# Order of the attention score matmuls and the previous batch's down projection in the first steps of a round, on the tensor and vector engines

A Trainium2 kernel in raw Bass, reviewed for correctness before it was run.

## The reference

~~~python
import numpy as np
import jax
import jax.numpy as jnp
def _softmax(x, axis=-1):
    return jax.nn.softmax(x, axis=axis)
def _gelu(x):
    return jax.nn.gelu(x, approximate=True)
def _silu(x):
    return jax.nn.silu(x)
def _sigmoid(x):
    return jax.nn.sigmoid(x)
def _layernorm(x, axis=-1, eps=1e-05):
    m = jnp.mean(x, axis=axis, keepdims=True)
    v = jnp.var(x, axis=axis, keepdims=True)
    return (x - m) / jnp.sqrt(v + eps)
def _scatter_add(tgt, idx, src, axis=0):
    return tgt.at[idx].add(src)
def _segment_sum(src, seg, n):
    return jax.ops.segment_sum(src, seg, n)
kernel_name = 'mk_seq_preln_d1_jaxref_r4_102af7'
def setup_inputs(seed: int=0):
    np.random.seed(seed)
    _w = jnp.asarray
    def _L0_attn_setup():
        import jax, jax.numpy as jnp
        import numpy as np
        EMB = 256
        HEADS = 16
        HEAD_DIM = EMB // HEADS
        BLOCK = 64
        N_GLOBAL = 4
        WINDOW = 128
        ROPE_BASE = 10000.0
        def rotate_half(x):
            x1 = x[..., ::2]
            x2 = x[..., 1::2]
            return jnp.stack((-x2, x1), axis=-1).reshape(x.shape)
        def rope_cos_sin(seq_len, dtype=jnp.float32):
            inv_freq = 1.0 / ROPE_BASE ** (jnp.arange(0, HEAD_DIM, 2, dtype=jnp.float32) / HEAD_DIM)
            pos = jnp.arange(seq_len, dtype=jnp.float32)
            freqs = jnp.outer(pos, inv_freq)
            emb = jnp.concatenate([freqs, freqs], -1)
            return (jnp.cos(emb)[None, None].astype(dtype), jnp.sin(emb)[None, None].astype(dtype))
        def block_mask(seq_len):
            i = jnp.arange(seq_len)[:, None]
            j = jnp.arange(seq_len)[None, :]
            blk = i // BLOCK == j // BLOCK
            glob = (i < N_GLOBAL) | (j < N_GLOBAL)
            slide = jnp.abs(i - j) <= WINDOW
            return (blk | glob | slide) & (j <= i)
        key = jax.random.key(seed)
        kx, kq, ko = jax.random.split(key, 3)
        B, S = (2, 512)
        x = jax.random.normal(kx, (B, S, EMB), jnp.float32)
        qkv_w = jax.random.normal(kq, (3 * EMB, EMB), jnp.float32) * EMB ** (-0.5)
        out_w = jax.random.normal(ko, (EMB, EMB), jnp.float32) * EMB ** (-0.5)
        return {'x': x, 'qkv_w': qkv_w, 'out_w': out_w}
    _L0_attn_in = _L0_attn_setup()
    def _L0_ffn_setup():
        import jax, jax.numpy as jnp
        import numpy as np
        D_IN, D_HID = (256, 1024)
        def _ternary(key, shape):
            return jax.random.randint(key, shape, -1, 2).astype(jnp.float32)
        def _tlin(x, w, s):
            return jnp.einsum('bsi,oi->bso', x, w) * s
        key = jax.random.key(seed)
        ks = jax.random.split(key, 12)
        inv = lambda fan: 1.0 / np.sqrt(fan).astype(np.float32)
        return {'x': jax.random.normal(ks[0], (4, 512, D_IN), dtype=jnp.float32), 'w1_w': _ternary(ks[1], (D_HID, D_IN)), 'w1_s': jax.random.uniform(ks[2], (D_HID,), dtype=jnp.float32) * inv(D_IN), 'w2_w': _ternary(ks[3], (D_HID, D_IN)), 'w2_s': jax.random.uniform(ks[4], (D_HID,), dtype=jnp.float32) * inv(D_IN), 'h1_w': _ternary(ks[5], (D_HID, D_HID)), 'h1_s': jax.random.uniform(ks[6], (D_HID,), dtype=jnp.float32) * inv(D_HID), 'h2_w': _ternary(ks[7], (D_HID, D_HID)), 'h2_s': jax.random.uniform(ks[8], (D_HID,), dtype=jnp.float32) * inv(D_HID), 'w3_w': _ternary(ks[9], (D_IN, D_HID)), 'w3_s': jax.random.uniform(ks[10], (D_IN,), dtype=jnp.float32) * inv(D_HID)}
    _L0_ffn_in = _L0_ffn_setup()
    _d = {'L0_attn_x': _L0_attn_in['x'], 'L0_attn_qkv_w': _L0_attn_in['qkv_w'], 'L0_attn_out_w': _L0_attn_in['out_w'], 'L0_ffn_w1_w': _L0_ffn_in['w1_w'], 'L0_ffn_w1_s': _L0_ffn_in['w1_s'], 'L0_ffn_w2_w': _L0_ffn_in['w2_w'], 'L0_ffn_w2_s': _L0_ffn_in['w2_s'], 'L0_ffn_h1_w': _L0_ffn_in['h1_w'], 'L0_ffn_h1_s': _L0_ffn_in['h1_s'], 'L0_ffn_h2_w': _L0_ffn_in['h2_w'], 'L0_ffn_h2_s': _L0_ffn_in['h2_s'], 'L0_ffn_w3_w': _L0_ffn_in['w3_w'], 'L0_ffn_w3_s': _L0_ffn_in['w3_s']}
    _x0 = _d['L0_attn_x']
    _d['L0_attn_x'] = jax.random.normal(jax.random.fold_in(jax.random.key(seed), 1), (8, 512, 256), dtype=_x0.dtype)
    del _x0
    return _d
def reference(L0_attn_x, L0_attn_qkv_w, L0_attn_out_w, L0_ffn_w1_w, L0_ffn_w1_s, L0_ffn_w2_w, L0_ffn_w2_s, L0_ffn_h1_w, L0_ffn_h1_s, L0_ffn_h2_w, L0_ffn_h2_s, L0_ffn_w3_w, L0_ffn_w3_s):
    def _L0_attn_ref(x, qkv_w, out_w):
        import jax, jax.numpy as jnp
        import numpy as np
        EMB = 256
        HEADS = 16
        HEAD_DIM = EMB // HEADS
        BLOCK = 64
        N_GLOBAL = 4
        WINDOW = 128
        ROPE_BASE = 10000.0
        def rotate_half(x):
            x1 = x[..., ::2]
            x2 = x[..., 1::2]
            return jnp.stack((-x2, x1), axis=-1).reshape(x.shape)
        def rope_cos_sin(seq_len, dtype=jnp.float32):
            inv_freq = 1.0 / ROPE_BASE ** (jnp.arange(0, HEAD_DIM, 2, dtype=jnp.float32) / HEAD_DIM)
            pos = jnp.arange(seq_len, dtype=jnp.float32)
            freqs = jnp.outer(pos, inv_freq)
            emb = jnp.concatenate([freqs, freqs], -1)
            return (jnp.cos(emb)[None, None].astype(dtype), jnp.sin(emb)[None, None].astype(dtype))
        def block_mask(seq_len):
            i = jnp.arange(seq_len)[:, None]
            j = jnp.arange(seq_len)[None, :]
            blk = i // BLOCK == j // BLOCK
            glob = (i < N_GLOBAL) | (j < N_GLOBAL)
            slide = jnp.abs(i - j) <= WINDOW
            return (blk | glob | slide) & (j <= i)
        B, S, E = x.shape
        scale = HEAD_DIM ** (-0.5)
        qkv = x @ qkv_w.T
        qkv = qkv.reshape(B, S, 3, HEADS, HEAD_DIM)
        qkv = jnp.transpose(qkv, (2, 0, 3, 1, 4))
        q, k, v = (qkv[0], qkv[1], qkv[2])
        cos, sin = rope_cos_sin(S, x.dtype)
        q = q * cos + rotate_half(q) * sin
        k = k * cos + rotate_half(k) * sin
        mask = block_mask(S)
        scores = jnp.einsum('bhqd,bhkd->bhqk', q, k) * scale
        scores = jnp.where(mask[None, None], scores, jnp.finfo(scores.dtype).min)
        attn = jax.nn.softmax(scores, axis=-1)
        out = jnp.einsum('bhqk,bhkd->bhqd', attn, v)
        out = jnp.transpose(out, (0, 2, 1, 3)).reshape(B, S, E)
        return out @ out_w.T
    def _L0_ffn_ref(x, w1_w, w1_s, w2_w, w2_s, h1_w, h1_s, h2_w, h2_s, w3_w, w3_s):
        import jax, jax.numpy as jnp
        import numpy as np
        D_IN, D_HID = (256, 1024)
        def _ternary(key, shape):
            return jax.random.randint(key, shape, -1, 2).astype(jnp.float32)
        def _tlin(x, w, s):
            return jnp.einsum('bsi,oi->bso', x, w) * s
        h = jax.nn.silu(_tlin(x, w1_w, w1_s)) * _tlin(x, w2_w, w2_s)
        h = jax.nn.gelu(_tlin(h, h1_w, h1_s), approximate=False)
        h = jax.nn.gelu(_tlin(h, h2_w, h2_s), approximate=False)
        return _tlin(h, w3_w, w3_s)
    x = L0_attn_x
    x = x + _L0_attn_ref(_layernorm(x, axis=-1), L0_attn_qkv_w, L0_attn_out_w)
    x = x + _L0_ffn_ref(_layernorm(x, axis=-1), L0_ffn_w1_w, L0_ffn_w1_s, L0_ffn_w2_w, L0_ffn_w2_s, L0_ffn_h1_w, L0_ffn_h1_s, L0_ffn_h2_w, L0_ffn_h2_s, L0_ffn_w3_w, L0_ffn_w3_s)
    return x
_drawn_inputs = setup_inputs
def setup_inputs(seed=0):
    import zlib
    import numpy as np
    out = dict(_drawn_inputs(seed))
    spreads = {}
    factors = {}
    for name, (base, spread) in spreads.items():
        noise = np.random.default_rng([zlib.crc32(name.encode()), seed]).standard_normal(out[name].shape)
        drawn = base * np.exp(spread * noise) if base else spread * noise
        out[name] = jnp.asarray(drawn.astype(out[name].dtype))
    for name, factor in factors.items():
        out[name] = (out[name] * factor).astype(out[name].dtype)
    return out
~~~

## The kernel before

This version passed the check below.

Parts that the change does not touch are left out, as marked.

~~~python
import concourse.bass as bass
from concourse import mybir
from contextlib import ExitStack
F32 = mybir.dt.float32
F32R = mybir.dt.float32r
U16 = mybir.dt.uint16
I32 = mybir.dt.int32
ALU = mybir.AluOpType
ACT = mybir.ActivationFunctionType
AX = mybir.AxisListType
P = 128
NB, SEQ, EMB = 8, 512, 256
HEADS, HD = 16, 16
HID = 1024
NT = SEQ // P
NF = EMB // P
NH = HID // P
HPT = P // HD
NGLOB = 4
SCALE = HD ** -0.5
LN_EPS = 1e-5
FAR_OFF = 3.0e38
UH = 4
UNITS = NT * HEADS // UH
GROUPS = HEADS // UH
LATER = UNITS - GROUPS
FAR = UNITS - 2 * GROUPS
KEYS = 2 * P
COLS = KEYS + NGLOB
SM_RING = 4
PARTS = 4
PAIRS = HEADS // 2
SPLIT_SCALE = (-SCALE, 1.0)
Q_PARTS, K_PARTS = (0, 0, 1, 1), (2, 3, 2, 3)
SAVES = PARTS
LOADS = 2 * NF
STAT_RING = 4
T_LAG, PV_LAG = 2, 3
HEADS_LAG, O_LAG, RES_LAG, APPLY_LAG, TURN_LAG, SPLIT_LAG = 7, 8, 9, 10, 11, 11
SPREAD_LAG = GROUPS + 1
STEPS = UNITS + PV_LAG
G_STEP = 2 * GROUPS - 2
W_UP, W_H1 = 0, 2 * NF * HID
W_H2 = W_H1 + NH * HID
W_DN = W_H2 + NH * HID
W_COLS = W_DN + NH * EMB
CHUNK = 2048
CHUNKS = W_COLS // CHUNK
EARLY_CHUNKS = 2
LATE_CHECK = 8
STATS_TILE, APPLY_TILE, LN1_TILE, QK_TILE = 0, 2, 5, 6
SPLIT_TILES = (8, 9, 11, 12)
HALF = SEQ // 2
GATED = 2 * NH
DEEP = 2 * NH
FFN_TILES = GATED + DEEP
HALVES = 2 * UNITS
B6_USES = 1 + 2 * NT
DOWN_BANKS = (3, 6, 3, 6)
B6_PROJECTED = (2, 4, 6, 8)
def tile_at(n, lag):
    i, rest = divmod(n - lag, GROUPS)
    return i if rest == 0 and 0 <= i < NT else None
def layer_kernel(nc, x, qkvT, outT, ffn_w, ffn_s, s3row, rope, mask, small, out):
    x_v = x.rearrange("b (t p) e -> b p t e", p=P)
    out_v = out.rearrange("b (t p) e -> b t p e", p=P)
    qk_scratch = [nc.dram_tensor(f"qk_scratch{f}", (2, PAIRS // NF, P, SEQ), F32, kind="Internal").ap()
                  for f in range(NF)]
    w_scratch = nc.dram_tensor("w_scratch", (P, W_COLS), F32, kind="Internal").ap()
    ctx = ExitStack()
    with ctx:
        def sem(name):
            return ctx.enter_context(nc.semaphore(name))
        base = (nc.sbuf_base + 31) // 32 * 32
        arena_bytes = (nc.sbuf_usable_end - base) // 32 * 32 - 64
        ctx.enter_context(nc.sbuf_tensor("arena", [P, arena_bytes // 4], F32))
# ... lines 77 to 86 left out
        W = sb("W", [P, W_COLS], F32R)
# ... lines 88 to 102 left out
        PT = sb("PT", [P, 2, 2, UH, P], at=b_at + PAIRS * (SEQ + 2 * P) * 4)
# ... lines 104 to 160 left out
        bank = [ctx.enter_context(nc.psum_tensor(f"bank{i}", [P, 512], F32)) for i in range(8)]
# ... lines 162 to 237 left out
        N_CONST = 5
        @block.sync
        def _(sp):
# ... lines 241 to 249 left out
            def save_split(b, f, kind):
                sp.wait_ge(split_done, at_round(b, 2 * NF, 2 * f + kind + 1))
                sp.nop(nofuse=True)
                if f == 0 and kind == 0 and not (isinstance(b, int) and b == 0):
                    for t in range(NT):
                        sp.wait_ge(stacked[t], at_round(b, 16 * LOADS, 0))
# ... lines 256 to 264 left out
            def load_stacks(b, t):
                if t == 0:
                    for saved in (saved for kinds in split_saved for saved in kinds):
                        sp.wait_ge(saved, at_round(b, 16 * SAVES, 16 * SAVES))
                        sp.nop(nofuse=True)
                    if not (isinstance(b, int) and b == 0):
                        sp.wait_ge(deep_done, at_round(b, DEEP, 0))
                        sp.nop(nofuse=True)
# ... lines 273 to 336 left out
        def _(pe):
# ... lines 338 to 367 left out
            def down_tile(b, t, general):
# ... lines 369 to 372 left out
                for kk in range(NH):
                    for part, h in enumerate((a_hi, a_lo)):
# ... lines 375 to 378 left out
                        mm = nc.tensor.matmul(bank[DOWN_BANKS[t]][:, 0:EMB], lhsT, rhs,
                                              start=(kk == 0 and part == 0), stop=(kk == NH - 1 and part == 1))
                mm.then_inc(down_done, 1)
            def out_projection(b, i):
                pe.wait_ge(b6_free, at_round(b, B6_USES, B6_PROJECTED[i] - 1))
                pe.wait_ge(pv_kept, at_round(b, NT, i + 1))
                for f in range(NF):
                    mm = nc.tensor.matmul(bank[6][:, 0:EMB], featT[:, f, i * P:(i + 1) * P], out_w[:, f, :],
                                          start=(f == 0), stop=(f == NF - 1))
                mm.then_inc(o_done, 1)
            def ln2_transposes(b, i):
                pe.wait_ge(b6_free, at_round(b, B6_USES, B6_PROJECTED[i]))
                pe.wait_ge(xn2_done, at_round(b, NT, i + 1))
                for f in range(NF):
                    mm = nc.tensor.transpose(bank[6][:, f * P:(f + 1) * P], xn[:, i, f * P:(f + 1) * P], ident)
                mm.then_inc(ln2_turned, 1)
            def attention(b, first, general=None):
                def global_scores():
                    pe.wait_ge(kg_done, at_round(b, 1, 1))
                    pe.wait_ge(vg_kept, at_round(b, 2, 2))
                    if not first:
                        pe.wait_ge(y_done, at_round(b, NT, 0))
                    for i in range(2):
                        for f in range(NF):
                            col = (i * NF + f) * HPT * NGLOB
                            mm = nc.tensor.matmul(bank[6][:, col:col + HPT * NGLOB],
                                                  q[:, f, (i + 2) * P:(i + 3) * P],
                                                  Kg[:, f, :, :].rearrange("p h j -> p (h j)"), start=True, stop=True)
                    mm.then_inc(g_done, 1)
                def scores(n):
                    i, g = n // GROUPS, n % GROUPS
                    if g == 0:
                        pe.wait_ge(stacked[i], at_round(b, 16 * LOADS, 16 * LOADS))
                    lo = 0 if i else P
                    for half in range(2):
                        hs = 2 * n + half
                        if hs >= 3:
                            pe.wait_ge(s_free, at_round(b, HALVES, hs - 2))
                        for c2 in range(2):
                            rows = slice(half * PARTS * HD, (half + 1) * PARTS * HD)
                            pair = g * UH // 2 + c2
                            mm = nc.tensor.matmul(bank[hs % 3][:, c2 * KEYS + lo:(c2 + 1) * KEYS],
                                                  Qs[rows, pair, i % 2, :],
                                                  Ks[rows, pair, i * P + lo - P:(i + 1) * P], start=True, stop=True)
                        mm.then_inc(s_done, 1)
                def transposes(n):
                    i = n // GROUPS
                    pe.wait_ge(exp_done, at_round(b, UNITS, n + 1))
                    if n:
                        pe.wait_ge(cur_kept, at_round(b, UNITS, n))
                    else:
                        pe.wait_ge(v_kept, at_round(b, 2 * NT, 2 * NT))
                    for c in range(UH):
                        mm = nc.tensor.transpose(bank[5][:, c * P:(c + 1) * P], unit_scores(n, P)[:, c, :], ident)
                    mm.then_inc(cur_turned, 1)
                    if i == 0:
                        return
                    m = n - GROUPS
                    if m:
                        pe.wait_ge(prev_kept, at_round(b, LATER, m))
                    for c in range(UH):
                        mm = nc.tensor.transpose(bank[4][:, c * P:(c + 1) * P], Sm[:, n % SM_RING, c, 0:P], ident)
                    mm.then_inc(prev_turned, 1)
                    if i == 1:
                        return
                    m = n - 2 * GROUPS
                    if m:
                        pe.wait_ge(glob_kept, at_round(b, FAR, m))
                    pe.wait_ge(pg_done, at_round(b, FAR, m + 1))
                    nc.tensor.transpose(bank[3][0:UH * NGLOB, 0:P], Pg[:, n % SM_RING, :], ident)\
                        .then_inc(glob_turned, 1)
                def weighted_values(n):
                    i, g = n // GROUPS, n % GROUPS
                    f = g * UH // HPT
                    pe.wait_ge(cur_kept, at_round(b, UNITS, n + 1))
                    if i:
                        pe.wait_ge(prev_kept, at_round(b, LATER, n - GROUPS + 1))
                        if i > 1:
                            pe.wait_ge(glob_kept, at_round(b, FAR, n - 2 * GROUPS + 1))
                        if g == 0:
                            pe.wait_ge(pv_kept, at_round(b, NT, i))
                    out = bank[7][:, f * P:(f + 1) * P]
                    v = (v_even, v_odd)[g % 2]
                    for side in ((1, 0) if i else (1,)):
                        for c in range(UH):
                            col = f * P + 32 * c
                            mm = nc.tensor.matmul(out[32 * c:32 * c + 32, :], v[:, i - 1 + side, col:col + 32],
                                                  PT[:, n % 2, side, c, :], start=(g % 2 == 0 and side == 1),
                                                  stop=(g % 2 == 1 and side == (0 if i == 1 else 1) and i < 2),
                                                  skip_group_check=True)
                    if i > 1:
                        mm = nc.tensor.matmul(out, Vg[:, g % 2, f * P:(f + 1) * P], PgT[:, n % 2, :],
                                              start=False, stop=(g % 2 == 1), skip_group_check=True)
                    if g == GROUPS - 1:
                        pe.wait_ge(rinv_spread, at_round(b, NT, i + 1))
                        for f in range(NF):
                            mm = nc.tensor.transpose(
                                bank[7][:, EMB + f * P:EMB + (f + 1) * P],
                                rinv_wide[:, f * HPT:(f + 1) * HPT, :].rearrange("p h d -> p (h d)"), ident)
                    mm.then_inc(pv_done, 1)
                def step(n):
                    if n < NT and not first:
                        if n == 1:
                            pe.wait_ge(vg_kept, at_round(b, 2, 2))
                        down_tile(b - 1, n, general)
                    if n < UNITS:
                        scores(n)
                    if 0 <= n - T_LAG < UNITS:
                        transposes(n - T_LAG)
                    if 0 <= n - PV_LAG < UNITS:
                        weighted_values(n - PV_LAG)
                    if (i := tile_at(n, TURN_LAG)) is not None:
                        ln2_transposes(b, i)
                    if n == G_STEP:
                        global_scores()
                    if (i := tile_at(n, O_LAG)) is not None:
                        out_projection(b, i)
                return step
            def ffn_tile(out, w_at, width, m, h_hi, h_lo, tiles, general, wait=None):
                for kk in range(tiles):
                    if wait is not None:
                        wait(kk)
                    lhsT = W[:, w_at + kk * width + m * P:w_at + kk * width + (m + 1) * P]
                    if general:
                        lhsT = lhsT.bitcast(F32)
                    for part, h in enumerate((h_hi, h_lo)):
                        rhs = h[:, kk, :].bitcast(F32) if general else h[:, kk, :]
                        mm = nc.tensor.matmul(out, lhsT, rhs, start=(kk == 0 and part == 0),
                                              stop=(kk == tiles - 1 and part == 1))
                return mm
            def gated_tile(b, s, general):
                half, m = s // NH, s % NH
                if s == 0:
                    pe.wait_ge(s_free, at_round(b, HALVES, HALVES))
                if s == 3:
                    pe.wait_ge(glob_kept, at_round(b, FAR, FAR))
                if m == 0:
                    pe.wait_ge(x2hi_done, at_round(b, NT, NT // 2 * (half + 1)))
                    pe.wait_ge(b6_free, at_round(b, B6_USES, B6_PROJECTED[NT // 2 * (half + 1) - 1] + 1))
                if s >= 4:
                    pe.wait_ge(ffn_free, at_round(b, FFN_TILES, s - 3))
                for u in range(2):
                    mm = ffn_tile(bank[s % 4][:, u * HALF:(u + 1) * HALF], W_UP + u * NF * HID, HID, m,
                                  x2_hi[:, :, half * HALF:(half + 1) * HALF],
                                  x2_lo[:, :, half * HALF:(half + 1) * HALF], NF, general)
                mm.then_inc(gated_done, 1)
            def ffn_hidden(b, general, last, step):
                between = {1: lambda: step and step(STEPS - 2),
                           2: lambda: (step and step(STEPS - 1), ln2_transposes(b, NT - 2)),
                           3: lambda: out_projection(b, NT - 1), 7: lambda: ln2_transposes(b, NT - 1)}
                for s in range(GATED):
                    if s in between:
                        between[s]()
                    gated_tile(b, s, general)
                for layer, (w_at, h_hi, h_lo) in enumerate(((W_H1, a_hi, a_lo), (W_H2, b_hi, b_lo))):
                    for m in range(NH):
                        before = GATED + NH * layer
                        pe.wait_ge(ffn_free, at_round(b, FFN_TILES, before + m - 3))
                        n = layer * NH + m
                        if n == LN1_TILE and not last:
                            ln1_transposes(b + 1)
                        if n == QK_TILE and not last:
                            qk_projection(b + 1)
                        wait = None
                        if m == 0:
                            def wait(kk, before=before):
                                if kk >= NH - 4:
                                    pe.wait_ge(ffn_free, at_round(b, FFN_TILES, before - NH + kk + 1))
                        ffn_tile(bank[m % 4][:, :], w_at, HID, m, h_hi, h_lo, NH, general, wait)\
                            .then_inc(deep_done, 1)
                if not last:
                    v_projection(b + 1)
            pe.wait_ge(consts_loaded, 16)
            ln1_transposes(0)
            pe.wait_ge(qkv_loaded, 16)
            qk_projection(0)
            pe.wait_ge(attn_loaded, 16 * N_CONST)
            v_projection(0)
            step = attention(0, True)
            for n in range(STEPS):
                step(n)
            pe.wait_ge(low_ready, 1)
            low_bits = pe.value_load(low_int[0:1, 0:1], min_val=0, max_val=1)
            def rounds(general):
                def one_round(b, last=False):
                    step = attention(b, False, general)
                    for n in range(STEPS - 2):
                        step(n)
                    ffn_hidden(b, general, last, step)
                ffn_hidden(0, general, False, None)
                with pe.Fori(1, NB - 1) as b:
                    one_round(b)
                one_round(NB - 1, last=True)
                for t in range(NT):
                    down_tile(NB - 1, t, general)
            with pe.If(low_bits):
                rounds(True)
            with pe.Else():
                rounds(False)
        @block.scalar
        def _(act):
            def keep_xnT(b):
                for f in range(NF):
                    act.wait_ge(ln1_turned, at_round(b, NF, f + 1))
                    nc.scalar.copy(featT[:, f, :], bank[4 + f][:, :]).then_inc(xnT_done, 1)
            def split_hi(b, n):
                f, kind = n // 2, n % 2
                act.wait_ge(rope_done, at_round(b, 2 * NF, n + 1))
                if f:
                    act.wait_ge(split_saved[0][kind], at_round(b, 16 * SAVES, 16 * SAVES))
                elif not (isinstance(b, int) and b == 0):
                    act.wait_ge(split_saved[1][kind], at_round(b, 16 * SAVES, 0))
                nc.scalar.activation(split[:, 2 * kind, :], (q, k)[kind][:, f, :], ACT.Copy,
# ... lines 592 to 600 left out
            def keep_x2hi(b, i):
# ... lines 602 to 605 left out
                nc.scalar.copy(x2_hi[:, :, i * P:(i + 1) * P],
                               bank[6][:, 0:EMB].rearrange("p (f q) -> p f q", f=NF)).then_inc(x2hi_done, 1)
            def attention(b, first):
                def exponentials(n):
                    i, g, r = n // GROUPS, n % GROUPS, n % STAT_RING
                    c0, c1 = (0 if i else P), (COLS if i > 1 else KEYS)
                    act.wait_ge(s_free, at_round(b, HALVES, 2 * n + 2))
                    if i > 1:
                        act.wait_ge(gs_placed, at_round(b, FAR, n - 2 * GROUPS + 1))
                    if i > 1 and g == 0:
                        act.wait_ge(rinv_done, at_round(b, NT, i - 1))
                    for c in range(UH):
# ... lines 618 to 622 left out
                def keep_prev(n):
                    act.wait_ge(prev_turned, at_round(b, LATER, n - GROUPS + 1))
                    act.wait_ge(pv_done, at_round(b, UNITS, n - 1))
                    nc.scalar.copy(PT[:, n % 2, 0, :, :].rearrange("p c q -> p (c q)"), bank[4][:, :])\
                        .then_inc(prev_kept, 1)
# ... lines 628 to 630 left out
                for n in range(STEPS):
                    if GROUPS <= n - T_LAG < UNITS:
                        keep_prev(n - T_LAG)
                    if n < UNITS:
                        exponentials(n)
                    if (i := tile_at(n, SPLIT_LAG)) is not None:
                        keep_x2hi(b, i)
                    if first and EARLY_CHUNKS <= n - LATE_CHECK < CHUNKS:
                        check_weights(n - LATE_CHECK)
            def check_weights(n):
# ... lines 641 to 645 left out
            def ffn_hidden(b, last):
# ... lines 647 to 664 left out
                for n in range(DEEP):
# ... lines 666 to 668 left out
                    s = scales[:, 2 + layer, m:m + 1]
                    if n == LN1_TILE and not last:
                        keep_xnT(b + 1)
                    act.wait_ge(deep_done, at_round(b, DEEP, n + 1))
                    nc.scalar.activation(h_hi[:, m, :], ps, ACT.Gelu, scale=s)
                    nc.scalar.activation(ps, ps, ACT.Gelu, scale=s).then_inc(gelu_done, 1)
                    if n in SPLIT_TILES and not last:
                        split_hi(b + 1, SPLIT_TILES.index(n))
                if not last:
                    keep_v(b + 1)
            keep_xnT(0)
# ... lines 680 to 693 left out
        def _(dve):
# ... lines 695 to 709 left out
                if n >= 2:
                    dve.wait_ge(rope_done, at_round(b, 2 * NF, n - 1))
                nc.vector.tensor_tensor(dst, src[:, :], cos_sin[:, 0, :], ALU.mult).then_inc(cos_done, 1)
                nc.vector.stream_shuffle(rot[:, n % 2, :], src[:, :], [p ^ 1 for p in range(32)])\
                    .then_inc(rot_done, 1)
            def split_lo(b, n):
                f, kind = n // 2, n % 2
                dve.wait_ge(qkhi_done, at_round(b, 2 * NF, n + 1))
                nc.vector.scalar_tensor_tensor(split[:, 2 * kind + 1, :], (q, k)[kind][:, f, :], SPLIT_SCALE[kind],
                                               split[:, 2 * kind, :].bitcast(F32), ALU.mult, ALU.subtract)\
                    .then_inc(split_done, 1)
            def keep_vg(b):
                dve.wait_ge(vg_done, at_round(b, 1, 1))
                for unit in range(2):
                    nc.vector.tensor_tensor(
                        Vg[:, unit, :].rearrange("p (f c d) -> p f c d", f=NF, d=HD),
                        bank[6][0:UH * NGLOB, 0:EMB].rearrange("p (f c d) -> p f c d", f=NF, d=HD),
                        vg_mask[:, unit, :].unsqueeze(1).unsqueeze(3).broadcast_to([UH * NGLOB, NF, 2 * UH, HD]),
                        ALU.mult).then_inc(vg_kept, 1)
            def global_keys(b):
                dve.wait_ge(rope_done, at_round(b, 2 * NF, 2 * NF))
                nc.vector.tensor_tensor(
                    Kg[:, :, :, :], k[:, :, 0:NGLOB].unsqueeze(2).broadcast_to([P, NF, HPT, NGLOB]),
                    headmask.unsqueeze(1).unsqueeze(3).broadcast_to([P, NF, HPT, NGLOB]), ALU.mult).then_inc(kg_done, 1)
            def finish_y(b, t):
                ps = bank[DOWN_BANKS[t]][:, 0:EMB]
                dve.wait_ge(down_done, at_round(b, NT, t + 1))
                nc.vector.tensor_tensor(ps, ps, s3[:, :], ALU.mult).then_inc(down_scaled, 1)
                dve.wait_ge(down_scaled, at_round(b, NT, t + 1))
                nc.vector.tensor_tensor(x_res[:, t, :], x_res[:, t, :], ps, ALU.add).then_inc(y_done, 1)
            def keep_heads(b, i):
                dve.wait_ge(pv_done, at_round(b, UNITS, GROUPS * (i + 1)))
                nc.vector.tensor_copy(inv_sum[:, :], bank[7][:, EMB:2 * EMB]).then_inc(inv_done, 1)
                dve.wait_ge(inv_done, at_round(b, NT, i + 1))
                nc.vector.tensor_tensor(featT[:, :, i * P:(i + 1) * P],
                                        bank[7][:, 0:EMB].rearrange("p (f q) -> p f q", f=NF),
                                        inv_sum[:, :].rearrange("p (f q) -> p f q", f=NF), ALU.mult)\
                    .then_inc(pv_kept, 1)
            def residual(b, i):
                dve.wait_ge(o_done, at_round(b, NT, i + 1))
                if i == 0 and not (isinstance(b, int) and b == 0):
                    dve.wait_ge(y_stored, at_round(b, 16 * NT, 0))
                nc.vector.tensor_tensor(x_res[:, i, :], x_in[:, i, :], bank[6][:, 0:EMB], ALU.add)\
                    .then_inc(b6_free, 1)
            def ln2_stats(b, i):
                dve.wait_ge(b6_free, at_round(b, B6_USES, B6_PROJECTED[i]))
                nc.vector.bn_stats(bn2[:, i, :], x_res[:, i, :]).then_inc(x1_done, 1)
            def ln2_moments(b, i):
                dve.wait_ge(x1_done, at_round(b, NT, i + 1))
                dve.nop(nofuse=True)
                nc.vector.bn_aggr(mv2[:, i, :], bn2[:, i, :]).then_inc(mv2_done, 1)
            def keep_x2lo(b, i):
                dve.wait_ge(x2hi_done, at_round(b, NT, i + 1))
                nc.vector.tensor_tensor(
                    x2_lo[:, :, i * P:(i + 1) * P], bank[6][:, 0:EMB].rearrange("p (f q) -> p f q", f=NF),
                    x2_hi[:, :, i * P:(i + 1) * P].bitcast(F32), ALU.subtract).then_inc(b6_free, 1)
            def attention(b, first):
                def global_scores():
                    dve.wait_ge(g_done, at_round(b, 1, 1))
                    nc.vector.tensor_copy(Gs[:, :, :, :].rearrange("p i h j -> p (i h j)"),
                                          bank[6][:, 0:2 * HEADS * NGLOB]).then_inc(b6_free, 1)
                    dve.wait_ge(b6_free, at_round(b, B6_USES, 1))
                    nc.vector.tensor_reduce(gmin[:, :, :].rearrange("p i h -> p (i h)"),
                                            Gs[:, :, :, :].rearrange("p i h j -> p (i h) j"),
                                            AX.X, ALU.min).then_inc(gs_done, 1)
                def masked_min(n):
                    i, g, r = n // GROUPS, n % GROUPS, n % STAT_RING
                    lo = 0 if i else P
                    if n >= GROUPS + SM_RING:
                        m = n - SM_RING
                        dve.wait_ge(prev_turned, at_round(b, LATER, m - GROUPS + 1))
                    elif n >= STAT_RING:
                        dve.wait_ge(exp_done, at_round(b, UNITS, n - STAT_RING + 1))
                    if n == 2 * GROUPS:
                        dve.wait_ge(gs_done, at_round(b, 1, 1))
                    for half in range(2):
                        hs = 2 * n + half
                        dve.wait_ge(s_done, at_round(b, HALVES, hs + 1))
                        dve.nop(nofuse=True)
                        for c2 in range(2):
                            c = 2 * c2 + half
                            h = g * UH + c
                            tt = nc.vector.tensor_tensor_reduce(
                                out=unit_scores(n, lo)[:, c, :], in0=bank[hs % 3][:, c2 * KEYS + lo:(c2 + 1) * KEYS],
                                in1=msk[:, int(i == 1), lo:KEYS], scale=1.0,
                                scalar=gmin[:, i - 2, h:h + 1] if i > 1 else FAR_OFF,
                                op0=ALU.add, op1=ALU.min, accum_out=smin[:, r, c:c + 1])
                        tt.then_inc(s_free, 1)
                def inverse_sums(i):
                    dve.wait_ge(exp_done, at_round(b, UNITS, GROUPS * (i + 1)))
                    if i:
                        dve.wait_ge(rinv_spread, at_round(b, NT, i))
                    nc.vector.reciprocal(rinv[:, :], rowsum[:, i % 2, :]).then_inc(rinv_done, 1)
                def keep_cur(n):
                    dve.wait_ge(cur_turned, at_round(b, UNITS, n + 1))
                    if n >= 2:
                        dve.wait_ge(pv_done, at_round(b, UNITS, n - 1))
                    nc.vector.tensor_copy(PT[:, n % 2, 1, :, :].rearrange("p c q -> p (c q)"), bank[5][:, :])\
                        .then_inc(cur_kept, 1)
                for n in range(STEPS):
                    if n < NT and not first:
                        finish_y(b - 1, n)
                    if (i := tile_at(n, HEADS_LAG)) is not None:
                        keep_heads(b, i)
                    if n < UNITS:
                        masked_min(n)
                    if (i := tile_at(n, SPLIT_LAG + 1)) is not None:
                        keep_x2lo(b, i)
                    if (i := tile_at(n, SPREAD_LAG)) is not None:
                        inverse_sums(i)
                    if (i := tile_at(n, RES_LAG)) is not None:
                        residual(b, i)
                    if 0 <= n - T_LAG < UNITS:
                        keep_cur(n - T_LAG)
                    if (i := tile_at(n, RES_LAG)) is not None:
                        ln2_stats(b, i)
                    if (i := tile_at(n, RES_LAG + 1)) is not None:
                        ln2_moments(b, i)
                    if n == G_STEP + 1:
                        global_scores()
                if first:
                    low_bits()
            def low_bits():
                dve.wait_ge(low_summed, CHUNKS)
                nc.vector.tensor_reduce(low_all[:, :], low_sum[:, :], AX.X, ALU.max).then_inc(low_found, 1)
                dve.wait_ge(low_moved, 16)
                nc.vector.tensor_reduce(low_max[:, :], low_row[:, :], AX.X, ALU.max).then_inc(low_found, 1)
                dve.wait_ge(low_found, 2)
                nc.vector.tensor_scalar(low_int[:, :], low_max[:, :], 0.0, None, ALU.is_gt).then_inc(low_ready, 1)
            def ffn_hidden(b, last):
                def up_lo(s):
                    half, m = s // NH, s % NH
                    cols = slice(half * HALF, (half + 1) * HALF)
                    dve.wait_ge(uphi_done, at_round(b, GATED, s + 1))
                    nc.vector.tensor_tensor(a_lo[:, m, cols], bank[s % 4][:, HALF:SEQ],
                                            a_hi[:, m, cols].bitcast(F32), ALU.subtract).then_inc(ffn_free, 1)
                for s in range(GATED):
                    up = bank[s % 4][:, HALF:SEQ]
                    dve.wait_ge(silu_done, at_round(b, GATED, s + 1))
                    nc.vector.scalar_tensor_tensor(up, up, scales[:, 1, s % NH:s % NH + 1], silu[:, s % 2, :],
                                                   ALU.mult, ALU.mult).then_inc(mul_done, 1)
                    if s:
                        up_lo(s - 1)
                    for at, stage, t in ((1, keep_heads, NT - 1), (1, keep_x2lo, NT - 2), (2, residual, NT - 1),
                                         (2, ln2_stats, NT - 1), (2, ln2_moments, NT - 1), (6, keep_x2lo, NT - 1)):
                        if s == at:
                            stage(b, t)
                up_lo(GATED - 1)
                for n in range(DEEP):
                    layer, m = n // NH, n % NH
                    h_hi, h_lo = ((b_hi, b_lo), (a_hi, a_lo))[layer]
                    dve.wait_ge(gelu_done, at_round(b, DEEP, n + 1))
                    nc.vector.tensor_tensor(h_lo[:, m, :], bank[m % 4][:, :], h_hi[:, m, :].bitcast(F32),
                                            ALU.subtract).then_inc(ffn_free, 1)
                    if not last:
                        for t in range(NT):
                            if n == STATS_TILE + t // 2:
                                ln1_stats(b + 1, t)
                            if n == APPLY_TILE + t // 2:
                                ln1_apply(b + 1, t)
                        if QK_TILE <= n < QK_TILE + 2 * NF:
                            rope(b + 1, n - QK_TILE)
                        if n in SPLIT_TILES:
                            split_lo(b + 1, SPLIT_TILES.index(n))
                        if n == SPLIT_TILES[-1]:
                            global_keys(b + 1)
                if not last:
                    keep_vg(b + 1)
            for t in range(NT):
                ln1_stats(0, t)
            for t in range(NT):
                ln1_apply(0, t)
            dve.wait_ge(consts_loaded, 16)
            dve.wait_ge(attn_loaded, 16 * N_CONST)
            for n in range(2 * NF):
                rope(0, n)
            for n in range(2 * NF):
                split_lo(0, n)
            global_keys(0)
            keep_vg(0)
            attention(0, True)
            ffn_hidden(0, False)
            with dve.Fori(1, NB - 1) as b:
                attention(b, False)
                ffn_hidden(b, False)
            attention(NB - 1, False)
            ffn_hidden(NB - 1, True)
            for t in range(NT):
                finish_y(NB - 1, t)
        @block.gpsimd
        def _(pool):
            def rsqrt(b, t, mv, ve, rstd, stats, ve_done, done):
                pool.wait_ge(stats, at_round(b, NT, t + 1))
                pool.nop(nofuse=True)
                nc.gpsimd.tensor_scalar(ve[:, t:t + 1], mv[:, t, 1:2], LN_EPS, None, ALU.add).then_inc(ve_done, 1)
                pool.wait_ge(ve_done, at_round(b, NT, t + 1))
                nc.gpsimd.tensor_tensor(rstd[:, t:t + 1], ve[:, t:t + 1], minus_half, ALU.pow).then_inc(done, 1)
            def ln1(b):
                for t in range(NT):
                    rsqrt(b, t, mv1, ve1, rstd1, mv1_done, ve1_done, rstd1_done)
            def rope(b):
                for n in range(2 * NF):
                    dst = (q, k)[n % 2][:, n // 2, :]
                    pool.wait_ge(rot_done, at_round(b, 2 * NF, n + 1))
                    nc.gpsimd.tensor_tensor(rot[:, n % 2, :], rot[:, n % 2, :], cos_sin[:, 1, :], ALU.mult)\
                        .then_inc(sin_done, 1)
                    pool.wait_ge(sin_done, at_round(b, 2 * NF, n + 1))
# ... lines 917 to 931 left out
            def attention(b):
                def spread_rinv(i):
                    pool.wait_ge(rinv_done, at_round(b, NT, i + 1))
                    if i:
                        pool.wait_ge(pv_done, at_round(b, UNITS, GROUPS * i))
                    pool.nop(nofuse=True)
                    nc.gpsimd.tensor_copy(rinv_wide[:, :, :],
                                          rinv[:, :].unsqueeze(2).broadcast_to([P, HEADS, HD]))\
                        .then_inc(rinv_spread, 1)
                def pack_global(n):
                    pool.wait_ge(exp_done, at_round(b, UNITS, n + 1))
                    pool.nop(nofuse=True)
                    nc.gpsimd.tensor_copy(Pg[:, n % SM_RING, :].rearrange("p (c j) -> p c j", j=NGLOB),
# ... lines 945 to 954 left out
                for n in range(STEPS):
                    if 2 * GROUPS <= n + 1 < UNITS:
                        place_global(n + 1)
                    if (i := tile_at(n, SPREAD_LAG)) is not None:
                        spread_rinv(i)
                    if 2 * GROUPS <= n - 1 < UNITS:
                        pack_global(n - 1)
                    if (t := tile_at(n, RES_LAG + 1)) is not None:
                        ln2(b, t)
                ln2(b, NT - 1)
# ... lines 965 to 977 left out
def rope_tables(np):
# ... lines 979 to 983 left out
    cos = np.tile(np.cos(emb).T, (HPT, 1))
    sin = np.tile((np.sin(emb) * sign).T, (HPT, 1))
    return np.ascontiguousarray(np.stack([cos, sin], 1).astype(np.float32))
def masks(np):
# ... lines 988 to 995 left out
    pick[:NGLOB] = np.tile(np.eye(NGLOB, dtype=np.float32), (1, UH))
# ... lines 997 to 1002 left out
def kernel(**inputs):
# ... lines 1004 to 1023 left out
    for name, a in arrays.items():
        feed[f"in_{name}"] = np.ascontiguousarray(a)
        args.append(nc.dram_tensor(f"in_{name}", a.shape, mybir.dt.from_np(a.dtype), kind="ExternalInput").ap())
    args.append(nc.dram_tensor("y", (NB, SEQ, EMB), F32, kind="ExternalOutput").ap())
# ... lines 1028 to 1031 left out
~~~

## The change

In the first four steps of each later round, the kernel interleaves the new batch's attention with the last FFN layer of the batch before. The change has TensorE issue `scores(n)` ahead of `down_tile(b - 1, n)`, and VectorE run `masked_min(n)` ahead of `finish_y(b - 1, n)`. The softmax chain of the new batch then starts earlier, and the down projection fills TensorE while VectorE and ScalarE work on the scores. The arithmetic is unchanged.

~~~diff
--- before.py
+++ after.py
@@ -476,14 +476,14 @@
                                 bank[7][:, EMB + f * P:EMB + (f + 1) * P],
                                 rinv_wide[:, f * HPT:(f + 1) * HPT, :].rearrange("p h d -> p (h d)"), ident)
                     mm.then_inc(pv_done, 1)
                 def step(n):
+                    if n < UNITS:
+                        scores(n)
                     if n < NT and not first:
                         if n == 1:
                             pe.wait_ge(vg_kept, at_round(b, 2, 2))
                         down_tile(b - 1, n, general)
-                    if n < UNITS:
-                        scores(n)
                     if 0 <= n - T_LAG < UNITS:
                         transposes(n - T_LAG)
                     if 0 <= n - PV_LAG < UNITS:
                         weighted_values(n - PV_LAG)
@@ -806,14 +806,14 @@
                         dve.wait_ge(pv_done, at_round(b, UNITS, n - 1))
                     nc.vector.tensor_copy(PT[:, n % 2, 1, :, :].rearrange("p c q -> p (c q)"), bank[5][:, :])\
                         .then_inc(cur_kept, 1)
                 for n in range(STEPS):
-                    if n < NT and not first:
-                        finish_y(b - 1, n)
                     if (i := tile_at(n, HEADS_LAG)) is not None:
                         keep_heads(b, i)
                     if n < UNITS:
                         masked_min(n)
+                    if n < NT and not first:
+                        finish_y(b - 1, n)
                     if (i := tile_at(n, SPLIT_LAG + 1)) is not None:
                         keep_x2lo(b, i)
                     if (i := tile_at(n, SPREAD_LAG)) is not None:
                         inverse_sums(i)
~~~

## The check

The check is the build for the chip, then a run in the instruction-level simulator with its race detector on. The run must end, and the outputs must be finite and agree with the reference within bounds. The ways it can end:

A. it passes
B. a data race: two accesses to the same memory (SBUF, PSUM or DRAM) that nothing orders, a PSUM bank conflict among them
C. a semaphore race: a wait that different increments can meet, or an increment or clear that is not ordered with a wait and can change what the wait sees
D. deadlock or hang: instructions wait on each other for ever, whether the build finds the cycle, the simulator stops, or the run times out
E. NaN or inf turns up in an output or on the way
F. wrong values: finite, but they differ from the reference by more than the check allows
G. a read of memory that was never written or still holds another tile's data, or an access out of bounds
H. the build refuses the kernel: no space, an operand or instruction that the hardware rules do not allow, or a check of the builder such as low-precision accumulation
I. the chip stops the program with an error

## The review, before the run

**Score banks at the round boundary (least trusted).** `scores(n)` writes `bank[hs % 3]`. Step 0 therefore writes bank 0 (hs=0) and bank 1 (hs=1). Its only bank guard is `if hs >= 3: pe.wait_ge(s_free, ...)`, so hs 0, 1 and 2 have none of their own.

The previous users of these banks are the second deep layer's tiles, in `bank[m % 4]`. Tiles n=12, 13, 14, 15 (m=4..7) use banks 0, 1, 2, 3. For each tile ScalarE rewrites the bank in place with Gelu. VectorE then reads all of it in `tensor_tensor(h_lo..., bank[m % 4][:, :], ...)` and increments `ffn_free`.

TensorE's last visible wait on that semaphore is before n=15: `before + m - 3` = 16+8+7-3 = 28 of 32. That covers the evacuations through n=11 only, so the last four are still open when the FFN ends.

The wait for all 32 has to sit in `down_tile`, whose opening lines are left out. It reads `a_lo` written at n=15 and writes bank 3. In the final round it directly follows the deep loop. In the old order `down_tile(b - 1, 0)` came first, so it also protected `scores(0)`. It now comes after.

Other paths that might order `scores(0)`:
- `stacked[0]`: the SP queue waits for the saves, and these wait for `split_done` = 4. VectorE issues that `split_lo` at n=12, after its n=12 subtract. Bank 0 is thus covered indirectly.
- `deep_done` at DEEP·b: this is TensorE's own progress and says nothing of VectorE's reads.
- `v_projection`: it very likely waits on `v_kept`, since the `Vg` product needs kept values. `keep_v` follows ScalarE's whole deep loop, so ScalarE's Gelu writes would be ordered, but not VectorE's.
- `vg_kept`, which does follow VectorE's last subtract, is waited for first at n == 1.

VectorE's n=13 read of bank 1 is therefore unordered with the hs=1 matmul into columns 128:256 and 384:512 of bank 1, in every round b >= 1. The DMA reload delay probably separates them in time, but no semaphore does. The Trainium skill's PSUM page states that TensorE writing and VectorE reading the same bank and quadrant together is a collision, and asks for semaphores guarding by bank.

`scores(1)` uses bank 2, and follows `down_tile(0)`, so it is safe. Round 0 has no preceding FFN and is safe.

**Deadlock.** `scores(1)` hs=3 needs `s_free` 1 from `masked_min(0)`, which needs only `scores(0)`. `finish_y(0)` needs `down_done` 1, issued before `scores(1)`. `scores(2)` hs=5 needs `s_free` 3, from `masked_min(1)` after `finish_y(0)`. `scores(3)` hs=7 needs `s_free` 5, from `masked_min(2)` after `finish_y(1)`. `transposes(1)` at step 3 needs `cur_kept` 1, after `finish_y(2)`, whose down tile is in step 2. No cycle appears. One would arise only if the left-out SP code waits for `y_done` before `load_stacks(b, 0)`, which is unlikely.

**Banks 3 and 6.** Down tiles keep their order. The `vg_kept` wait still precedes tile 1 in bank 6. `global_scores` still waits for all `y_done` at step 6, before global transposes reach bank 3 at step 10. Safe.

**SBUF.** `Qs`, `Ks` and `PT` appear to share the `b_hi`/`b_lo` region. The reload waits for `deep_done`, so it is safe. `masked_min(0)` still waits for `s_done`, which TensorE signals after all of the last round's transposes of `Sm`. `x_res` is updated by step 3 and overwritten by `residual` from step 9. Safe.

**Counts, shapes, numerics.** No increment is added or removed, and no operand changes. Values would agree if the orders hold.

Chances: A 13%, B 78%, C 2%, D 4%, E 0.5%, F 1.5%, G 0.5%, H 0.3%, I 0.2%.

Forecast: B

## The result

The version failed with a data race.

~~~text
PsumBankConflict: PSUM bank conflict (core 0): PE WRITE(bank1) and the earlier DVE READ(bank1) both use PSUM bank 1, partitions 0-31, and nothing orders them: the earlier instruction is DVE instruction #275 and engine PE is only synchronized with DVE instructions through #274. Two engines may not access one 2048-byte PSUM bank within the same 32-partition quadrant at the same time, reads included and whether or not their bytes overlap (here partitions 0-127 on DVE and 0-127 on PE): the bank is one single-ported RAM per partition and the hardware does not arbitrate. On trn2 the NEFF runs to completion and NRT reports TRAINIUM_NC_ERROR_TYPE_PSUM_COLLISION (NRT_EXEC_COMPLETED_WITH_ERR, code 1004), a colliding read can return corrupted data and a colliding Activation or DVE write is mostly dropped; measured for every pairing of a PE write, an Activation read or write and a DVE read or write in one block, clean across quadrants and across banks. Order the two with a semaphore wait, or put them on different banks. (neuron-cc's scheduler fences such pairs, in a pass concourse does not run; Tile serializes the accesses to each PSUM bank.)
Prior Instruction I-8025 : DVE TensorTensor wait:S[gelu_done]>=14 out=[dt.float32r@a_lo_51_set+2560:[[4096, 128], [1, 512]]] in=[dt.float32@bank1_set:[[512, 128], [1, 512]], dt.float32@a_hi_50_set+2560:[[4096, 128], [1, 512]]] op=AluOpType.subtract  update:S[ffn_free]++1
Current Instruction I-4190 :  PE Matmult out=[dt.float32@bank1_set+128:[[512, 128], [1, 128]]] in=[dt.float32r@Ks_60_set+262144:[[4096, 64], [1, 128]], dt.float32r@Qs_61_set+131072:[[2048, 64], [1, 128]]] start_tensor_calc=True stop_tensor_calc=True tile_size=(64, 128) tile_position=(64, 0) 
~~~

## The repair

A later version passed the same check. Against the failing version:

~~~diff
--- before.py
+++ after.py
@@ -401,18 +401,20 @@
                     for i in range(2):
                         for f in range(NF):
                             col = (i * NF + f) * HPT * NGLOB
                             mm = nc.tensor.matmul(bank[6][:, col:col + HPT * NGLOB],
                                                   q[:, f, (i + 2) * P:(i + 3) * P],
                                                   Kg[:, f, :, :].rearrange("p h j -> p (h j)"), start=True, stop=True)
                     mm.then_inc(g_done, 1)
                 def scores(n):
                     i, g = n // GROUPS, n % GROUPS
+                    if n == 0 and not first:
+                        pe.wait_ge(ffn_free, at_round(b, FFN_TILES, 0))
                     if g == 0:
                         pe.wait_ge(stacked[i], at_round(b, 16 * LOADS, 16 * LOADS))
                     lo = 0 if i else P
                     for half in range(2):
                         hs = 2 * n + half
                         if hs >= 3:
                             pe.wait_ge(s_free, at_round(b, HALVES, hs - 2))
                         for c2 in range(2):
                             rows = slice(half * PARTS * HD, (half + 1) * PARTS * HD)
~~~

## Why

**The two instructions.** The earlier one is VectorE's `nc.vector.tensor_tensor(h_lo[:, m, :], bank[m % 4][:, :], ...)` in the deep loop. It waits for `gelu_done` at 14, which is `n + 1`, so n = 13. Its output `a_lo` belongs to the second layer, and offset 2560 is 5 × 512, so m = 5. That gives bank 5 % 4 = 1.

The later one is a score matmul. Tile position (64, 0) means half = 1. The output starts at column 128, so c2 = 0 and `lo` = P, hence i = 0. The offsets 131072 = 64 × 2048 and 262144 = 64 × 4096 leave nothing within the row, so pair = 0 and g = 0. This is `scores(0)` with hs = 1, and hs % 3 = 1.

**What ordered them before.** `scores` guards its banks only with `if hs >= 3: pe.wait_ge(s_free, ...)`. The first writes of a round to banks 0, 1 and 2 carry no guard of their own. TensorE's last visible `ffn_free` wait in the deep loop is at 16 + 8 + 7 - 3 = 28, which covers VectorE's reads through n = 11.

In the old `step`, `down_tile(b - 1, 0)` came ahead of `scores(0)`. That tile reads `a_lo`, which VectorE finishes only at n = 15, and writes bank 3, which VectorE reads at n = 15. The old version passed and only order changed, so the ordering came from `down_tile`. The wait itself is in lines left out.

**What the change broke.** With `scores(n)` moved up, the n = 0 matmuls issue before that wait. `scores(0)` still waits for `stacked[0]`. The reload behind it follows the saves, and these follow `split_done`. VectorE's last `split_lo` comes at n = 12, so that chain covers the n = 12 read of bank 0 but not the n = 13 read of bank 1. The message agrees: TensorE is synchronized through #274, one short of #275, and the first report falls on bank 1.

**The repair.** Two lines are added at the head of `scores`:

`if n == 0 and not first:` and `pe.wait_ge(ffn_free, at_round(b, FFN_TILES, 0))`

By its use elsewhere, `at_round(b, FFN_TILES, 0)` asks for all FFN increments of the earlier rounds. The last comes from VectorE's n = 15 subtract, so VectorE's FFN reads of banks 0 to 3 are finished before the first score matmul. The increment sits on the reading instruction itself, so this is a real order and not a way round the check. ScalarE's in-place Gelu precedes the same subtract through `gelu_done`, so it is covered too.

The wait adds no cycle: the later version ran to its end, and in the printed code no wait ahead of VectorE's n = 15 subtract looks to the new batch's scores. `not first` is right because no FFN precedes round 0. Hs = 2 in bank 2 follows in the same queue.

**What has no part in it.** The swap of `finish_y` and `masked_min` on VectorE does not matter here: the n = 13 read precedes both in VectorE's queue. The repair keeps both reorderings.

**Not settled.** The round is not certain: a plain 14 fits round 0's FFN against round 1's scores, but `at_round` is left out. Which path brings TensorE exactly to #274 is not shown either, since `global_keys` stands between the last `split_lo` and the n = 13 subtract.

## On a chip

The order is missing in the code, so a run on a chip could go wrong: the Trainium skill's PSUM page says a TensorE write meeting a VectorE read in one bank and quadrant raises a collision error, and the read mostly returns wrong data, which here would enter `a_lo`. Whether the two would really overlap is not shown; the reload behind `stacked[0]` starts only after `deep_done` has counted the last deep tile, so the gap may often hide it.

## The review in hindsight

The review was right in letter and place. The deciding step was to set the unguarded hs 0 to 2 against the last users of the same physical banks, and to count TensorE's last wait as 28 of 32.

It then followed the indirect route through `stacked[0]` and `split_done` to its end at n = 12. That let it predict bank 1 and the n = 13 subtract, not bank 0, and columns 128:256; the message names exactly these. It inferred the wait inside `down_tile` from what that tile reads and writes, and the repair's added `ffn_free` wait fits that inference. No real flaw shows against the run.

## What to carry to other kernels

When two calls on one engine are swapped, list the waits each one performs and ask which later instructions relied on them only by queue order. At a phase boundary, map each first use of a PSUM bank to its last user in the phase before, and find the increment by that user which the new user waits for; a guard such as `if hs >= 3` says nothing of the earlier phase. Follow indirect semaphore chains to the exact instruction they cover, since one may protect bank 0 and stop an instruction short of bank 1.
